# A change to a kernel

A Trainium2 kernel in raw Bass. Each change is traced through the code before it is run; then its result is given, and at the end why.

## The inputs

From the reference program:

~~~python
kernel_name = 'mk_conv_preact_d1_conv_nchw64_r2_faa51e'
_drawn_inputs = setup_inputs
def setup_inputs(seed: int=0):
    np.random.seed(seed)
    _w = jnp.asarray
    def _rec_inputs():
        import jax
        import jax.numpy as jnp
        _gk = jax.random.key(seed)
        x = 7.22e-05 + 1 * jax.random.normal(jax.random.fold_in(_gk, 1), (32, 32, 32, 32), jnp.float32)
        return x
    x = _rec_inputs()
    def _L0_conv_setup():
        import jax, jax.numpy as jnp
        import numpy as np
        PS = 8
        E = 8
        def patchify(x, ps):
            B, C, h, w = x.shape
            nv, nh = (h // ps, w // ps)
            xp = jnp.pad(x, ((0, 0), (0, 0), (1, 1), (1, 1)))
            k = ps + 2
            iv = jnp.arange(nv)[:, None] * ps + jnp.arange(k)[None, :]
            ih = jnp.arange(nh)[:, None] * ps + jnp.arange(k)[None, :]
            win = xp[:, :, iv[:, None, :, None], ih[None, :, None, :]]
            return win.reshape(B * nv * nh, C, k, k)
        def unpatchify(y, h, w, ps):
            y = y[:, :, 1:-1, 1:-1]
            nv, nh = (h // ps, w // ps)
            C = y.shape[1]
            p = y.reshape(-1, C, nv * nh, ps * ps)
            B = p.shape[0]
            p = p.transpose(0, 1, 3, 2)
            p = p.reshape(B, C, ps, ps, nv, nh)
            p = p.transpose(0, 1, 4, 2, 5, 3)
            return p.reshape(B, C, h, w)
        key = jax.random.key(seed)
        k1, k2, k3 = jax.random.split(key, 3)
        C = 32
        x = jax.random.normal(k1, (32, C, 32, 32), dtype=jnp.float32)
        Wg = jax.random.normal(k2, (C, E), dtype=jnp.float32) * 0.05
        bg = jnp.zeros((E,), dtype=jnp.float32)
        Wexp = jax.random.normal(k3, (E, C, C, 3, 3), dtype=jnp.float32) * 0.05
        bexp = jnp.zeros((E, C), dtype=jnp.float32)
        return {'x': x, 'Wg': Wg, 'bg': bg, 'Wexp': Wexp, 'bexp': bexp}
    _L0_conv_all = _L0_conv_setup()
    _L0_conv_in = {k: v for k, v in _L0_conv_all.items() if k in ('Wg', 'bg', 'Wexp', 'bexp')}
    del _L0_conv_all
    return {'x': x, 'L0_conv_Wg': _L0_conv_in['Wg'], 'L0_conv_bg': _L0_conv_in['bg'], 'L0_conv_Wexp': _L0_conv_in['Wexp'], 'L0_conv_bexp': _L0_conv_in['bexp']}
def setup_inputs(seed=0):
    import zlib
    import numpy as np
    out = dict(_drawn_inputs(seed))
    spreads = {'L0_conv_bg': (0.0, 0.1), 'L0_conv_bexp': (0.0, 0.8)}
    factors = {}
    for name, (base, spread) in spreads.items():
        noise = np.random.default_rng([zlib.crc32(name.encode()), seed]).standard_normal(out[name].shape)
        drawn = base * np.exp(spread * noise) if base else spread * noise
        out[name] = jnp.asarray(drawn.astype(out[name].dtype))
    for name, factor in factors.items():
        out[name] = (out[name] * factor).astype(out[name].dtype)
    return out
~~~

## The kernel

This version passes the check below.

~~~python
from contextlib import ExitStack
import concourse.bass as bass
from concourse import mybir
B, C, H, W = 32, 32, 32, 32
E, TAPS, PS = 8, 3, 8
NB = 5
NP = NB * NB
GI, GROUPS = 4, B // 4
GN = GI * NP
PIX = PS * PS
WIN = PS + 2
PITCH = NB * PS + 2
KROWS = PS * WIN
KC = TAPS * C + 1
NW = TAPS * C
WG = C // 16
PARTS = 3
LOT, LOTS = NB, NP // NB
CH = 5
CHUNKS = [(t, min(CH, NW - t)) for t in range(0, NW, CH)]
WARM_UP = 10
C_ID, C_OWN, C_PATCH, C_CODE, C_END = 0, 128, 256, 256 + NP, 384 + NP
ROUTING_AT = {0: "turn", 1: "logits", 6: "select"}
def group_order(has_next):
    chunks = [("chunk", c) for c in range(len(CHUNKS))] if has_next else []
    order = []
    for n in range(NP):
        order.append(("conv", n))
        if has_next and n in ROUTING_AT:
            order.append((ROUTING_AT[n],))
        if n > max(ROUTING_AT) and len(chunks) > 3:
            order.append(chunks.pop(0))
        if n >= LOT and n % LOT == 3:
            order.append(("blocks", n // LOT - 1))
    order.append(("blocks", LOTS - 1))
    order += chunks
    return order + [("channels", 0), ("channels", 1)]
def build(nc, x, wg, bg, wexp, bexp, consts, out):
    fp32, bf16 = mybir.dt.float32, mybir.dt.bfloat16
    ALU, ACT, AX = mybir.AluOpType, mybir.ActivationFunctionType, mybir.AxisListType
    with ExitStack() as ctx:
        def sb(name, shape, dt=fp32):
            return ctx.enter_context(nc.sbuf_tensor(name, shape, dt))
        def bank(name, banks=1):
            return ctx.enter_context(nc.psum_tensor(name, [128, 512 * banks], fp32))
        def sem(name):
            return ctx.enter_context(nc.semaphore(name))
        XG = [sb(f"XG{u}", [128, GN, KROWS]) for u in range(2)]
        WS = [sb(f"WS{u}", [128, GN, NW]) for u in range(2)]
        XR = [sb(f"XR{u}", [128, GI, 256]) for u in range(2)]
        XN = sb("XN", [128, PITCH * PITCH])
        WIND = sb("WIND", [128, NP * WIN * WIN])
        Y = sb("Y", [PIX, GI, NP * C])
        Z = [sb(f"Z{i}", [128, LOT, PIX]) for i in range(2)]
        KEPT = sb("KEPT", [64, GI, 4, C * 4])
        WP = sb("WP", [128, C, TAPS, KC], bf16)
        BT = sb("BT", [128, WG])
        CONST = sb("CONST", [128, C_END])
        IDB = sb("IDB", [128, 128], bf16)
        WGT = sb("WGT", [C, E])
        BG = sb("BG", [128, E])
        STATS = sb("STATS", [128, GROUPS, 12])
        MV = sb("MV", [128, GROUPS, 2])
        VAR, ROOT, RSTD, NEWT = (sb(n, [128, GROUPS]) for n in ("VAR", "ROOT", "RSTD", "NEWT"))
        SUMS = sb("SUMS", [128, NP])
        FEAT = [sb(f"FEAT{u}", [128, C]) for u in range(2)]
        FEATT = sb("FEATT", [C, GN])
        LOGIT, LMINUS, LEXP, LCODE = (sb(n, [128, E]) for n in ("LOGIT", "LMINUS", "LEXP", "LCODE"))
        LMAX, LSUM, LPICK, PROB = (sb(n, [128, 1]) for n in ("LMAX", "LSUM", "LPICK", "PROB"))
        HOT = sb("HOT", [128, 128], bf16)
        PSEL = sb("PSEL", [128, NP])
        HOTT = sb("HOTT", [128, GN], bf16)
        PB = [sb(f"PB{u}", [128, NP]) for u in range(2)]
        XALL = WS[1][:].rearrange("p n w -> p (n w)")[:, 0:GROUPS * H * W].rearrange("p (g f) -> p g f", g=GROUPS)
        XC = WIND[:, 0:H * W]
        ident = CONST[:, C_ID:C_ID + 128]
        WROW = WG * TAPS * KC
        spare = XG[1][:].rearrange("p n k -> p (n k)")
        WR = spare[:, 0:WG * C * 9]
        W0 = spare[:, 1024:1024 + WROW]
        WPART = spare[:, 2048:2048 + PARTS * WROW // 2].bitcast(bf16).rearrange("p (t f) -> p t f", t=PARTS)
        conv_bank = [bank(f"conv_bank{i}") for i in range(2)]
        chunk_bank = [bank(f"chunk_bank{i}") for i in range(2)]
        channels_bank = [bank(f"channels_bank{i}") for i in range(2)]
        blocks_bank = bank("blocks_bank", 2)
        parts_dram = nc.dram_tensor("weight_parts", (PARTS, 128, WROW), bf16).ap()
        windows_dram = [nc.dram_tensor(f"windows{u}", (GI * C * NP, WIN * WIN), fp32).ap() for u in range(2)]
        sums_dram = [nc.dram_tensor(f"sums{u}", (GI * C, NP), fp32).ap() for u in range(2)]
        x_loaded = [sem(f"x_loaded{g}") for g in range(GROUPS)]
        xc_loaded = sem("xc_loaded")
        w_loaded, bias_loaded, small_loaded = sem("w_loaded"), sem("bias_loaded"), sem("small_loaded")
        parts_split, parts_written, wp_loaded = sem("parts_split"), sem("parts_written"), sem("wp_loaded")
        pads_set = sem("pads_set")
        chain = sem("chain")
        var_ready, root_ready, normalised = sem("var_ready"), sem("root_ready"), sem("normalised")
        windows_ready, windows_written = sem("windows_ready"), sem("windows_written")
        sums_ready, sums_written, feat_loaded = sem("sums_ready"), sem("sums_written"), sem("feat_loaded")
        xg_loaded = [sem(f"xg_loaded{u}") for u in range(2)]
        residual_loaded = [sem(f"residual_loaded{u}") for u in range(2)]
        turned, feat_ready, logits_done = sem("turned"), sem("feat_ready"), sem("logits_done")
        centred, exp_done = sem("centred"), sem("exp_done")
        onehot_ready, select_done, select_copied = sem("onehot_ready"), sem("select_done"), sem("select_copied")
        chunk_done, chunk_copied = sem("chunk_done"), sem("chunk_copied")
        conv_done, z_ready = sem("conv_done"), sem("z_ready")
        blocks_done, blocks_copied = sem("blocks_done"), sem("blocks_copied")
        pool_go, pe_go, kept_ready = sem("pool_go"), sem("pe_go"), sem("kept_ready")
        channels_done, out_ready, out_stored = sem("channels_done"), sem("out_ready"), sem("out_stored")
        NCH = len(CHUNKS)
        x_rows = x.rearrange("(g b) c h w -> g (b c) (h w)", b=GI)
        x_rows_all = x.rearrange("b c h w -> (b c) (h w)")
        x_quarters = x.rearrange("b c (v r) w -> (c v) b (r w)", v=4)
        out_quarters = out.rearrange("b c (v r) w -> (c v) b (r w)", v=4)
        block = ctx.enter_context(nc.Block())
        @block.sync
        def _(sp):
            sp.dma_start(XALL[:, 0, :], x_rows[0]).then_inc(x_loaded[0], 16)
            sp.dma_start(WR, wexp.rearrange("e (g c) i h w -> (e g) (c i h w)", c=WG)).then_inc(w_loaded, 16)
            sp.dma_start(BT[:], bexp.rearrange("e (g c) -> (e g) c", c=WG)).then_inc(bias_loaded, 16)
            def write_windows(g, u):
                sp.wait_ge(windows_ready, g + 1)
                sp.dma_start(windows_dram[u].rearrange("(p k) w -> p (k w)", k=NP), WIND[:]
                             ).then_inc(windows_written, 16)
            def read_patches(u):
                for ky in range(TAPS):
                    sp.dma_start(XG[u][ky * C:(ky + 1) * C],
                                 windows_dram[u].rearrange("(n j) w -> j n w", j=C)[:, :, ky * WIN:ky * WIN + KROWS]
                                 ).then_inc(xg_loaded[u], 16)
            def quarters(g, u):
                sp.dma_start(XR[u][:], x_quarters[:, bass.ds(g * GI, GI), :]).then_inc(residual_loaded[u], 16)
            sp.wait_ge(pads_set, 3)
            write_windows(0, 0)
            sp.wait_ge(windows_written, 16)
            read_patches(0)
            for g in range(1, GROUPS):
                sp.dma_start(XALL[:, g, :], x_rows[g]).then_inc(x_loaded[g], 16)
            sp.wait_ge(parts_split, 1)
            sp.dma_start(parts_dram.rearrange("t p f -> p t f"), WPART).then_inc(parts_written, 16)
            sp.wait_ge(parts_written, 16)
            sp.wait_ge(pads_set, 4)
            sp.dma_start(WP[0:PARTS * E].rearrange("p c k m -> p (c k m)"),
                         parts_dram.rearrange("t (e g) f -> (t e) (g f)", g=16)).then_inc(wp_loaded, 16)
            quarters(0, 0)
            write_windows(1, 1)
            sp.wait_ge(pads_set, 5)
            def group(g, u, has_next, has_second, i):
                if has_next:
                    sp.wait_ge(windows_written, g * 16 + 32)
                if has_second:
                    sp.dma_start(XC, x_rows_all[bass.ds((g + 2) * GI * C, GI * C), :]).then_inc(xc_loaded, 16)
                if has_next:
                    read_patches(1 - u)
                    sp.wait_ge(out_stored, g * 32 + 16)
                    quarters(g + 1, 1 - u)
                if has_second:
                    write_windows(g + 2, u)
                for q in range(2):
                    sp.wait_ge(out_ready, g * 2 + q + 1)
                    sp.dma_start(out_quarters[:, bass.ds(g * GI + 2 * q, 2), :],
                                 XR[u][:, 2 * q:2 * q + 2, :]).then_inc(out_stored, 16)
            sp.sem_inc(out_stored, 16)
            with sp.Fori(0, 3) as i:
                for u in range(2):
                    group(i * 2 + u, u, True, True, i)
            group(6, 0, True, False, 3)
            group(7, 1, False, False, 3)
            sp.wait_ge(out_stored, 16 + 32 * GROUPS)
        @block.gpsimd
        def _(pool):
            pool.dma_start(CONST[:], consts).then_inc(small_loaded, 16)
            pool.dma_start(WGT[:], wg).then_inc(small_loaded, 16)
            pool.dma_start(BG[:], bass.AP(bg.tensor, 0, [[0, 128], [1, E]])).then_inc(small_loaded, 16)
            regions = [(XN[:], 0.0), (HOT[:], 0.0), (XG[0][TAPS * C:KC], 1.0), (WP[:], 0.0)]
            for n, (region, value) in enumerate(regions):
                nc.gpsimd.memset(region, value).then_inc(pads_set, 1)
                pool.wait_ge(pads_set, n + 1)
            def features(g, u):
                pool.wait_ge(sums_ready, g + 1)
                pool.sem_inc(pool_go, 1)
                pool.dma_start(sums_dram[u], SUMS[:]).then_inc(sums_written, 16)
                pool.wait_ge(sums_written, g * 16 + 16)
                pool.sem_inc(pool_go, 1)
                pool.dma_start(FEAT[u][0:GN], sums_dram[u].rearrange("p k -> (p k)").rearrange("(n j) -> n j", j=C)
                               ).then_inc(feat_loaded, 16)
            def crop(g):
                done = 0
                for lot in range(LOTS):
                    pool.wait_ge(blocks_copied, g * LOTS + lot + 1)
                    pool.sem_inc(pool_go, 1)
                    whole = (lot + 1) * LOT * C // NP
                    for b in range(GI):
                        kept = nc.gpsimd.tensor_copy(
                            bass.AP(KEPT, b * 16 * C + done * 4, [[GI * 16 * C, PIX], [4 * C, 4], [1, 4 * (whole - done)]]
                                    ).rearrange("p h (c v) -> p h c v", v=4),
                            bass.AP(Y, b * NP * C + done * NP,
                                    [[GI * NP * C, PIX], [1, 4], [NP, whole - done], [NB, 4]]))
                        if lot == LOTS - 1:
                            kept.then_inc(kept_ready, 1)
                    done = whole
            features(0, 0)
            features(1, 1)
            pool.wait_ge(parts_written, 16)
            nc.gpsimd.memset(XG[1][TAPS * C:KC], 1.0).then_inc(pads_set, 1)
            with pool.Fori(0, (GROUPS - 2) // 2) as i:
                for u in range(2):
                    pool.wait_ge(feat_loaded, (i * 2 + u) * 16 + 32)
                    pool.sem_inc(pool_go, 1)
                    features(i * 2 + u + 2, u)
                    crop(i * 2 + u)
            crop(GROUPS - 2)
            crop(GROUPS - 1)
        @block.vector
        def _(dve):
            steps = [0]
            def then_next(ins):
                steps[0] += 1
                ins.then_inc(chain, 1)
                dve.wait_ge(chain, steps[0])
            def restart_chain():
                dve.sem_clear(chain)
                steps[0] = 0
            def statistics(first, end, turn):
                for g in range(first, end):
                    dve.wait_ge(x_loaded[g], 16)
                    for h in range(2):
                        last = nc.vector.bn_stats(STATS[:, g, 6 * h:6 * h + 6], XALL[:, g, 512 * h:512 * (h + 1)])
                then_next(last)
                for g in range(first, end):
                    last = nc.vector.bn_aggr(MV[:, g, :], STATS[:, g, :])
                then_next(last)
                r, t, v = (a[:, first:end] for a in (RSTD, NEWT, VAR))
                nc.vector.tensor_scalar(v, MV[:, first:end, 1], 1e-5, None, ALU.add).then_inc(var_ready, 1)
                dve.wait_ge(root_ready, turn)
                then_next(nc.vector.reciprocal(r, ROOT[:, first:end]))
                then_next(nc.vector.tensor_tensor(t, r, r, ALU.mult))
                then_next(nc.vector.tensor_tensor(t, t, v, ALU.mult))
                then_next(nc.vector.tensor_scalar(t, t, -0.5, 1.5, ALU.mult, ALU.add))
                then_next(nc.vector.tensor_tensor(r, r, t, ALU.mult))
            def normalise(g, rows):
                inside = bass.AP(XN, PITCH + 1, [[PITCH * PITCH, 128], [PITCH, H], [1, W]])
                nc.vector.tensor_scalar(inside, rows.rearrange("p (h w) -> p h w", w=W),
                                        MV[:, bass.ds(g, 1), 0], RSTD[:, bass.ds(g, 1)],
                                        ALU.subtract, ALU.mult).then_inc(normalised, 1)
                dve.wait_ge(normalised, g + 1)
            def windows(g, first, end):
                size = NB * WIN * WIN
                for vi in range(first, end):
                    last = nc.vector.tensor_copy(
                        WIND[:, vi * size:(vi + 1) * size].rearrange("p (h r s) -> p h r s", h=NB, r=WIN),
                        bass.AP(XN, vi * PS * PITCH, [[PITCH * PITCH, 128], [PS, NB], [PITCH, WIN], [1, WIN]]))
                if end == NB:
                    last.then_inc(windows_ready, 1)
            def sums(g):
                dve.wait_ge(windows_ready, g + 1)
                if not isinstance(g, int) or g:
                    dve.wait_ge(sums_written, g * 16)
                nc.vector.tensor_reduce(SUMS[:], WIND[:].rearrange("p (k w) -> p k w", k=NP),
                                        AX.X, ALU.add).then_inc(sums_ready, 1)
            def split_weights():
                then_next(nc.vector.memset(W0, 0.0))
                dve.wait_ge(w_loaded, 16)
                raw = WR.rearrange("p (c i k x) -> p c k i x", c=WG, i=C, k=TAPS)
                w0 = W0.rearrange("p (c x m) -> p c x m", c=WG, x=TAPS)
                for kx in range(TAPS):
                    nc.vector.tensor_copy(w0[:, :, kx, 0:TAPS * C].rearrange("p c (k i) -> p c k i", k=TAPS),
                                          raw[:, :, :, :, kx])
                dve.wait_ge(bias_loaded, 16)
                then_next(nc.vector.tensor_copy(w0[:, :, 0, TAPS * C], BT[:]))
                then_next(nc.vector.tensor_copy(WPART[:, 0, :], W0))
                then_next(nc.vector.tensor_tensor(W0, W0, WPART[:, 0, :], ALU.subtract))
                then_next(nc.vector.tensor_copy(WPART[:, 1, :], W0))
                then_next(nc.vector.tensor_tensor(W0, W0, WPART[:, 1, :], ALU.subtract))
                nc.vector.tensor_copy(WPART[:, 2, :], W0).then_inc(parts_split, 1)
            def turn(g):
                dve.wait_ge(turned, g + 1)
                nc.vector.tensor_copy(FEATT[:], chunk_bank[0][0:C, 0:GN]).then_inc(feat_ready, 1)
            def routing(g):
                dve.wait_ge(logits_done, g + 1)
                then_next(nc.vector.scalar_tensor_tensor(LOGIT[0:GN], chunk_bank[0][0:GN, 128:128 + E],
                                                         1.0 / (WIN * WIN), BG[0:GN], ALU.mult, ALU.add))
                then_next(nc.vector.tensor_reduce(LMAX[0:GN], LOGIT[0:GN], AX.X, ALU.max))
                nc.vector.tensor_scalar(LMINUS[0:GN], LOGIT[0:GN], LMAX[0:GN], None,
                                        ALU.subtract).then_inc(centred, 1)
                dve.wait_ge(centred, g + 1)
                then_next(nc.vector.scalar_tensor_tensor(LCODE[0:GN], LMINUS[0:GN], 0.0,
                                                         CONST[0:GN, C_CODE:C_CODE + E], ALU.is_ge, ALU.mult))
                then_next(nc.vector.tensor_reduce(LPICK[0:GN], LCODE[0:GN], AX.X, ALU.min))
                nc.vector.tensor_scalar(HOT[0:GN], CONST[0:GN, C_CODE:C_CODE + 128], LPICK[0:GN], None, ALU.is_equal)
                dve.wait_ge(exp_done, g + 1)
                then_next(nc.vector.reciprocal(PROB[0:GN], LSUM[0:GN]))
                nc.vector.tensor_scalar(PSEL[0:GN], CONST[0:GN, C_PATCH:C_PATCH + NP], PROB[0:GN], None,
                                        ALU.mult).then_inc(onehot_ready, 1)
            def selection(g, u):
                dve.wait_ge(select_done, g + 1)
                nc.vector.tensor_copy(HOTT[:], chunk_bank[1][:, 0:GN])
                nc.vector.tensor_copy(PB[u][:], chunk_bank[1][:, 128:128 + NP]).then_inc(select_copied, 1)
            def weigh(g, u, lot):
                dve.wait_ge(conv_done, g * LOTS + lot + 1)
                prob = bass.AP(PB[u], lot * LOT, [[NP, 128], [1, LOT], [0, PIX]])
                nc.vector.scalar_tensor_tensor(Z[lot % 2][:],
                                               conv_bank[lot % 2][:, 0:LOT * PIX].rearrange("p (n s) -> p n s", s=PIX),
                                               0.0, prob, ALU.max, ALU.mult).then_inc(z_ready, 1)
            def residual(g, u, q, i):
                dve.wait_ge(residual_loaded[u], 16 * (i + 1))
                dve.wait_ge(channels_done, g * 2 + q + 1)
                cells = XR[u][:, 2 * q:2 * q + 2, :].rearrange("p b (r h s) -> p (b r) h s", h=4, s=PS)
                blocks = channels_bank[q][:].rearrange("p (h r s) -> p r h s", h=4, s=PS)
                nc.vector.tensor_tensor(cells, blocks, cells, ALU.add).then_inc(out_ready, 1)
            statistics(0, 1, 1)
            dve.wait_ge(pads_set, 2)
            normalise(0, XALL[:, 0, :])
            windows(0, 0, NB)
            sums(0)
            split_weights()
            dve.wait_ge(small_loaded, 16 * 3)
            nc.vector.tensor_copy(IDB[:], ident)
            turn(0)
            routing(0)
            selection(0, 0)
            statistics(1, GROUPS, 2)
            dve.wait_ge(windows_written, 16)
            normalise(1, XALL[:, 1, :])
            windows(1, 0, NB)
            sums(1)
            restart_chain()
            def group(g, u, has_next, has_second, i):
                if has_next:
                    turn(g + 1)
                    routing(g + 1)
                weigh(g, u, 0)
                if has_next:
                    selection(g + 1, 1 - u)
                if has_second:
                    dve.wait_ge(xc_loaded, g * 16 + 16)
                    normalise(g + 2, XC)
                weigh(g, u, 1)
                if has_second:
                    windows(g + 2, 0, NB)
                weigh(g, u, 2)
                if has_second:
                    sums(g + 2)
                for lot in range(3, LOTS):
                    weigh(g, u, lot)
                for q in range(2):
                    residual(g, u, q, i)
                restart_chain()
            with dve.Fori(0, 3) as i:
                for u in range(2):
                    group(i * 2 + u, u, True, True, i)
            group(6, 0, True, False, 3)
            group(7, 1, False, False, 3)
        @block.scalar
        def _(act):
            act.wait_ge(var_ready, 1)
            nc.scalar.activation(ROOT[:, 0:1], VAR[:, 0:1], ACT.Sqrt).then_inc(root_ready, 1)
            def exponent(g):
                act.wait_ge(centred, g + 1)
                nc.scalar.activation(LEXP[0:GN], LMINUS[0:GN], ACT.Exp, accum_out=LSUM[0:GN]).then_inc(exp_done, 1)
            def chunk(g, u, c):
                t, n = CHUNKS[c]
                act.wait_ge(chunk_done, g * NCH + c + 1)
                nc.scalar.copy(bass.AP(WS[u], t, [[GN * NW, KC], [1, n], [NW, GN]]),
                               chunk_bank[c % 2][0:KC, 0:n * GN].rearrange("p (t n) -> p t n", n=GN)
                               ).then_inc(chunk_copied, 1)
            def blocks(g, lot):
                act.wait_ge(blocks_done, g * LOTS + lot + 1)
                nc.scalar.copy(Y[:, :, lot * LOT * C:(lot + 1) * LOT * C].rearrange("p b (n c) -> p n b c", c=C),
                               blocks_bank[0:PIX, 0:LOT * 128].rearrange("p (n b c) -> p n b c", n=LOT, b=GI)
                               ).then_inc(blocks_copied, 1)
            exponent(0)
            for c in range(NCH):
                chunk(0, 0, c)
            act.wait_ge(var_ready, 2)
            nc.scalar.activation(ROOT[:, 1:], VAR[:, 1:], ACT.Sqrt).then_inc(root_ready, 1)
            def group(g, u, has_next):
                for step in group_order(has_next):
                    if step[0] == "select":
                        exponent(g + 1)
                    elif step[0] == "chunk":
                        chunk(g + 1, 1 - u, step[1])
                    elif step[0] == "blocks":
                        blocks(g, step[1])
            with act.Fori(0, 3) as i:
                for u in range(2):
                    group(i * 2 + u, u, True)
            group(6, 0, True)
            group(7, 1, False)
        @block.tensor
        def _(pe):
            def turn(g, u):
                pe.wait_ge(feat_loaded, g * 16 + 16)
                nc.tensor.transpose(chunk_bank[0][0:C, 0:GN], FEAT[u][0:GN, :], CONST[0:GN, C_ID:C_ID + GN]
                                    ).then_inc(turned, 1)
            def logits(g):
                pe.wait_ge(feat_ready, g + 1)
                nc.tensor.matmul(chunk_bank[0][0:GN, 128:128 + E], FEATT[:], WGT[:],
                                 start=True, stop=True).then_inc(logits_done, 1)
            def select(g):
                pe.wait_ge(onehot_ready, g + 1)
                nc.tensor.matmul(chunk_bank[1][:, 0:GN], HOT[0:GN, :], IDB[0:GN, 0:GN], start=True, stop=True)
                nc.tensor.matmul(chunk_bank[1][:, 128:128 + NP], CONST[0:GN, C_OWN:C_OWN + 128],
                                 PSEL[0:GN], start=True, stop=True).then_inc(select_done, 1)
            def chunk(g, c):
                t, n = CHUNKS[c]
                if c < 2:
                    pe.wait_ge(select_copied, g + 1)
                else:
                    pe.wait_ge(chunk_copied, g * NCH + c - 1)
                for j in range(n):
                    kx, co = divmod(t + j, C)
                    last = nc.tensor.matmul(chunk_bank[c % 2][0:KC, j * GN:(j + 1) * GN],
                                            WP[:, co, kx, :], HOTT[:], start=True, stop=True)
                last.then_inc(chunk_done, 1)
            def conv(u, n):
                for kx in range(TAPS):
                    for b in range(GI):
                        patch = b * NP + n
                        o = conv_bank[n // LOT % 2][b * C:(b + 1) * C, n % LOT * PIX:(n % LOT + 1) * PIX]
                        taps = bass.AP(XG[u], patch * KROWS + kx, [[GN * KROWS, KC], [WIN, PS], [1, PS]])
                        last = nc.tensor.matmul(o, WS[u][0:KC, patch, kx * C:(kx + 1) * C], taps,
                                                start=kx == 0, stop=kx == TAPS - 1)
                return last
            def blocks(g, lot):
                pe.wait_ge(z_ready, g * LOTS + lot + 1)
                if lot:
                    pe.wait_ge(blocks_copied, g * LOTS + lot)
                pe.sem_inc(pe_go, 1)
                for j in range(LOT):
                    last = nc.tensor.transpose(blocks_bank[0:PIX, j * 128:(j + 1) * 128], Z[lot % 2][:, j, :], ident)
                last.then_inc(blocks_done, 1)
            def channels(g, q):
                for b in range(2):
                    pe.wait_ge(kept_ready, g * GI + 2 * q + b + 1)
                    pe.sem_inc(pe_go, 1)
                    for hi in range(4):
                        at = (hi * 2 + b) * PIX
                        last = nc.tensor.transpose(channels_bank[q][:, at:at + PIX], KEPT[:, 2 * q + b, hi],
                                                   CONST[0:PIX, C_ID:C_ID + PIX])
                last.then_inc(channels_done, 1)
            pe.wait_ge(small_loaded, 16 * 3)
            turn(0, 0)
            logits(0)
            select(0)
            pe.wait_ge(wp_loaded, 16)
            for c in range(NCH):
                chunk(0, c)
            pe.wait_ge(xg_loaded[0], 16 * TAPS)
            dense = WP[:].rearrange("p c k m -> p (c k m)")[:, 0:512]
            for _ in range(WARM_UP):
                nc.tensor.matmul(channels_bank[0][:], IDB[:], dense, start=True, stop=True)
            def group(g, u, has_next, i):
                pe.wait_ge(chunk_copied, (g + 1) * NCH)
                pe.wait_ge(xg_loaded[u], 16 * TAPS * (i + 1))
                for step in group_order(has_next):
                    if step[0] == "conv":
                        last = conv(u, step[1])
                        if step[1] % LOT == LOT - 1:
                            last.then_inc(conv_done, 1)
                    elif step[0] == "turn":
                        turn(g + 1, 1 - u)
                    elif step[0] == "logits":
                        logits(g + 1)
                    elif step[0] == "select":
                        select(g + 1)
                    elif step[0] == "chunk":
                        chunk(g + 1, step[1])
                    elif step[0] == "blocks":
                        blocks(g, step[1])
                    else:
                        channels(g, step[1])
            with pe.Fori(0, 3) as i:
                for u in range(2):
                    group(i * 2 + u, u, True, i)
            group(6, 0, True, 3)
            group(7, 1, False, 3)
def constants():
    import numpy as np
    c = np.zeros((128, C_END), np.float32)
    c[:, C_ID:C_ID + 128] = np.eye(128)
    for b in range(GI):
        for n in range(NP):
            c[b * NP + n, C_OWN + b * C:C_OWN + (b + 1) * C] = 1.0
            c[b * NP + n, C_PATCH + n] = 1.0
    c[:, C_CODE:C_CODE + 128] = 1.0
    for part in range(PARTS):
        c[:, C_CODE + part * E:C_CODE + (part + 1) * E] = np.arange(E) - E
    return c
def kernel(x, L0_conv_Wg, L0_conv_bg, L0_conv_Wexp, L0_conv_bexp):
    import numpy as np
    import concourse.bacc as bacc
    from concourse.bass_utils import run_bass_kernel_spmd
    nc = bacc.Bacc("TRN2", target_bir_lowering=False, num_devices=1)
    given = {"x": x, "wg": L0_conv_Wg, "bg": L0_conv_bg, "wexp": L0_conv_Wexp, "bexp": L0_conv_bexp}
    arrays = {name: np.ascontiguousarray(a) for name, a in given.items()}
    arrays["consts"] = constants()
    args = [nc.dram_tensor(name, a.shape, mybir.dt.from_np(a.dtype), kind="ExternalInput").ap()
            for name, a in arrays.items()]
    out = nc.dram_tensor("out", (B, C, H, W), mybir.dt.float32, kind="ExternalOutput").ap()
    build(nc, *args, out)
    result = run_bass_kernel_spmd(nc, [arrays], core_ids=[0])
    return result.results[0]["out"]
~~~

## The check

Each version is built for the chip and then run in the instruction-level simulator with its race detector on. The run must end, and the outputs must be finite and agree with the reference within bounds. A version can fail by a data race, a semaphore race, a deadlock, NaN or inf, wrong values, a read of memory that it has not written, or a refusal by the build. The simulator fills memory that was never written with NaN and refuses most reads of bytes that still belong to an earlier tile.

## Change 1, to the kernel above

~~~diff
--- before.py
+++ after.py
@@ -20,7 +20,7 @@
 CHUNKS = [(t, min(CH, NW - t)) for t in range(0, NW, CH)]
 WARM_UP = 10
 C_ID, C_OWN, C_PATCH, C_CODE, C_END = 0, 128, 256, 256 + NP, 384 + NP
-ROUTING_AT = {0: "turn", 1: "logits", 6: "select"}
+ROUTING_AT = {4: "turn", 5: "logits", 9: "select"}
 def group_order(has_next):
     chunks = [("chunk", c) for c in range(len(CHUNKS))] if has_next else []
     order = []
@@ -30,6 +30,8 @@
             order.append((ROUTING_AT[n],))
         if n > max(ROUTING_AT) and len(chunks) > 3:
             order.append(chunks.pop(0))
+            if n % 5 == 4:
+                order.append(chunks.pop(0))
         if n >= LOT and n % LOT == 3:
             order.append(("blocks", n // LOT - 1))
     order.append(("blocks", LOTS - 1))
@@ -83,6 +85,7 @@
         chunk_bank = [bank(f"chunk_bank{i}") for i in range(2)]
         channels_bank = [bank(f"channels_bank{i}") for i in range(2)]
         blocks_bank = bank("blocks_bank", 2)
+        FIRST_BANKS = chunk_bank + conv_bank
         parts_dram = nc.dram_tensor("weight_parts", (PARTS, 128, WROW), bf16).ap()
         windows_dram = [nc.dram_tensor(f"windows{u}", (GI * C * NP, WIN * WIN), fp32).ap() for u in range(2)]
         sums_dram = [nc.dram_tensor(f"sums{u}", (GI * C, NP), fp32).ap() for u in range(2)]
@@ -90,11 +93,12 @@
         xc_loaded = sem("xc_loaded")
         w_loaded, bias_loaded, small_loaded = sem("w_loaded"), sem("bias_loaded"), sem("small_loaded")
         parts_split, parts_written, wp_loaded = sem("parts_split"), sem("parts_written"), sem("wp_loaded")
-        pads_set = sem("pads_set")
+        pads_set, ones_set, pool_chain = sem("pads_set"), sem("ones_set"), sem("pool_chain")
         chain = sem("chain")
         var_ready, root_ready, normalised = sem("var_ready"), sem("root_ready"), sem("normalised")
         windows_ready, windows_written = sem("windows_ready"), sem("windows_written")
         sums_ready, sums_written, feat_loaded = sem("sums_ready"), sem("sums_written"), sem("feat_loaded")
+        first_sums_written, first_feat_loaded = sem("first_sums_written"), sem("first_feat_loaded")
         xg_loaded = [sem(f"xg_loaded{u}") for u in range(2)]
         residual_loaded = [sem(f"residual_loaded{u}") for u in range(2)]
         turned, feat_ready, logits_done = sem("turned"), sem("feat_ready"), sem("logits_done")
@@ -116,6 +120,8 @@
             sp.dma_start(XALL[:, 0, :], x_rows[0]).then_inc(x_loaded[0], 16)
             sp.dma_start(WR, wexp.rearrange("e (g c) i h w -> (e g) (c i h w)", c=WG)).then_inc(w_loaded, 16)
             sp.dma_start(BT[:], bexp.rearrange("e (g c) -> (e g) c", c=WG)).then_inc(bias_loaded, 16)
+            for g in range(1, 5):
+                sp.dma_start(XALL[:, g, :], x_rows[g]).then_inc(x_loaded[g], 16)
             def write_windows(g, u):
                 sp.wait_ge(windows_ready, g + 1)
                 sp.dma_start(windows_dram[u].rearrange("(p k) w -> p (k w)", k=NP), WIND[:]
@@ -127,21 +133,13 @@
                                  ).then_inc(xg_loaded[u], 16)
             def quarters(g, u):
                 sp.dma_start(XR[u][:], x_quarters[:, bass.ds(g * GI, GI), :]).then_inc(residual_loaded[u], 16)
-            sp.wait_ge(pads_set, 3)
             write_windows(0, 0)
             sp.wait_ge(windows_written, 16)
             read_patches(0)
-            for g in range(1, GROUPS):
+            for g in range(5, GROUPS):
                 sp.dma_start(XALL[:, g, :], x_rows[g]).then_inc(x_loaded[g], 16)
-            sp.wait_ge(parts_split, 1)
-            sp.dma_start(parts_dram.rearrange("t p f -> p t f"), WPART).then_inc(parts_written, 16)
-            sp.wait_ge(parts_written, 16)
-            sp.wait_ge(pads_set, 4)
-            sp.dma_start(WP[0:PARTS * E].rearrange("p c k m -> p (c k m)"),
-                         parts_dram.rearrange("t (e g) f -> (t e) (g f)", g=16)).then_inc(wp_loaded, 16)
             quarters(0, 0)
             write_windows(1, 1)
-            sp.wait_ge(pads_set, 5)
             def group(g, u, has_next, has_second, i):
                 if has_next:
                     sp.wait_ge(windows_written, g * 16 + 32)
@@ -166,18 +164,31 @@
             sp.wait_ge(out_stored, 16 + 32 * GROUPS)
         @block.gpsimd
         def _(pool):
-            pool.dma_start(CONST[:], consts).then_inc(small_loaded, 16)
-            pool.dma_start(WGT[:], wg).then_inc(small_loaded, 16)
-            pool.dma_start(BG[:], bass.AP(bg.tensor, 0, [[0, 128], [1, E]])).then_inc(small_loaded, 16)
-            regions = [(XN[:], 0.0), (HOT[:], 0.0), (XG[0][TAPS * C:KC], 1.0), (WP[:], 0.0)]
-            for n, (region, value) in enumerate(regions):
-                nc.gpsimd.memset(region, value).then_inc(pads_set, 1)
-                pool.wait_ge(pads_set, n + 1)
+            steps = [0]
+            def then_next(ins):
+                steps[0] += 1
+                ins.then_inc(pool_chain, 1)
+                pool.wait_ge(pool_chain, steps[0])
+            def split_weights():
+                pool.wait_ge(pads_set, 1)
+                pool.wait_ge(w_loaded, 16)
+                raw = WR.rearrange("p (c i k x) -> p c k i x", c=WG, i=C, k=TAPS)
+                w0 = W0.rearrange("p (c x m) -> p c x m", c=WG, x=TAPS)
+                for kx in range(TAPS):
+                    nc.gpsimd.tensor_copy(w0[:, :, kx, 0:TAPS * C].rearrange("p c (k i) -> p c k i", k=TAPS),
+                                          raw[:, :, :, :, kx])
+                pool.wait_ge(bias_loaded, 16)
+                then_next(nc.gpsimd.tensor_copy(w0[:, :, 0, TAPS * C], BT[:]))
+                then_next(nc.gpsimd.tensor_copy(WPART[:, 0, :], W0))
+                then_next(nc.gpsimd.tensor_tensor(W0, W0, WPART[:, 0, :], ALU.subtract))
+                then_next(nc.gpsimd.tensor_copy(WPART[:, 1, :], W0))
+                then_next(nc.gpsimd.tensor_tensor(W0, W0, WPART[:, 1, :], ALU.subtract))
+                nc.gpsimd.tensor_copy(WPART[:, 2, :], W0).then_inc(parts_split, 1)
             def features(g, u):
                 pool.wait_ge(sums_ready, g + 1)
                 pool.sem_inc(pool_go, 1)
                 pool.dma_start(sums_dram[u], SUMS[:]).then_inc(sums_written, 16)
-                pool.wait_ge(sums_written, g * 16 + 16)
+                pool.wait_ge(sums_written, g * 16)
                 pool.sem_inc(pool_go, 1)
                 pool.dma_start(FEAT[u][0:GN], sums_dram[u].rearrange("p k -> (p k)").rearrange("(n j) -> n j", j=C)
                                ).then_inc(feat_loaded, 16)
@@ -196,13 +207,15 @@
                         if lot == LOTS - 1:
                             kept.then_inc(kept_ready, 1)
                     done = whole
-            features(0, 0)
+            split_weights()
+            pool.wait_ge(parts_split, 1)
+            nc.gpsimd.memset(XG[0][TAPS * C:KC], 1.0).then_inc(ones_set, 1)
             features(1, 1)
             pool.wait_ge(parts_written, 16)
-            nc.gpsimd.memset(XG[1][TAPS * C:KC], 1.0).then_inc(pads_set, 1)
+            nc.gpsimd.memset(XG[1][TAPS * C:KC], 1.0).then_inc(ones_set, 1)
             with pool.Fori(0, (GROUPS - 2) // 2) as i:
                 for u in range(2):
-                    pool.wait_ge(feat_loaded, (i * 2 + u) * 16 + 32)
+                    pool.wait_ge(feat_loaded, (i * 2 + u) * 16 + 16)
                     pool.sem_inc(pool_go, 1)
                     features(i * 2 + u + 2, u)
                     crop(i * 2 + u)
@@ -251,25 +264,12 @@
                     last.then_inc(windows_ready, 1)
             def sums(g):
                 dve.wait_ge(windows_ready, g + 1)
-                if not isinstance(g, int) or g:
-                    dve.wait_ge(sums_written, g * 16)
+                if isinstance(g, int) and g == 1:
+                    dve.wait_ge(first_sums_written, 16)
+                elif not isinstance(g, int):
+                    dve.wait_ge(sums_written, (g - 1) * 16)
                 nc.vector.tensor_reduce(SUMS[:], WIND[:].rearrange("p (k w) -> p k w", k=NP),
                                         AX.X, ALU.add).then_inc(sums_ready, 1)
-            def split_weights():
-                then_next(nc.vector.memset(W0, 0.0))
-                dve.wait_ge(w_loaded, 16)
-                raw = WR.rearrange("p (c i k x) -> p c k i x", c=WG, i=C, k=TAPS)
-                w0 = W0.rearrange("p (c x m) -> p c x m", c=WG, x=TAPS)
-                for kx in range(TAPS):
-                    nc.vector.tensor_copy(w0[:, :, kx, 0:TAPS * C].rearrange("p c (k i) -> p c k i", k=TAPS),
-                                          raw[:, :, :, :, kx])
-                dve.wait_ge(bias_loaded, 16)
-                then_next(nc.vector.tensor_copy(w0[:, :, 0, TAPS * C], BT[:]))
-                then_next(nc.vector.tensor_copy(WPART[:, 0, :], W0))
-                then_next(nc.vector.tensor_tensor(W0, W0, WPART[:, 0, :], ALU.subtract))
-                then_next(nc.vector.tensor_copy(WPART[:, 1, :], W0))
-                then_next(nc.vector.tensor_tensor(W0, W0, WPART[:, 1, :], ALU.subtract))
-                nc.vector.tensor_copy(WPART[:, 2, :], W0).then_inc(parts_split, 1)
             def turn(g):
                 dve.wait_ge(turned, g + 1)
                 nc.vector.tensor_copy(FEATT[:], chunk_bank[0][0:C, 0:GN]).then_inc(feat_ready, 1)
@@ -305,22 +305,24 @@
                 cells = XR[u][:, 2 * q:2 * q + 2, :].rearrange("p b (r h s) -> p (b r) h s", h=4, s=PS)
                 blocks = channels_bank[q][:].rearrange("p (h r s) -> p r h s", h=4, s=PS)
                 nc.vector.tensor_tensor(cells, blocks, cells, ALU.add).then_inc(out_ready, 1)
+            for n, region in enumerate((W0, XN[:], HOT[:], WP[:])):
+                nc.vector.memset(region, 0.0).then_inc(pads_set, 1)
             statistics(0, 1, 1)
-            dve.wait_ge(pads_set, 2)
+            dve.wait_ge(pads_set, 4)
             normalise(0, XALL[:, 0, :])
             windows(0, 0, NB)
             sums(0)
-            split_weights()
             dve.wait_ge(small_loaded, 16 * 3)
             nc.vector.tensor_copy(IDB[:], ident)
+            statistics(1, 2, 2)
             turn(0)
             routing(0)
             selection(0, 0)
-            statistics(1, GROUPS, 2)
             dve.wait_ge(windows_written, 16)
             normalise(1, XALL[:, 1, :])
             windows(1, 0, NB)
             sums(1)
+            statistics(2, GROUPS, 3)
             restart_chain()
             def group(g, u, has_next, has_second, i):
                 if has_next:
@@ -350,27 +352,43 @@
             group(7, 1, False, False, 3)
         @block.scalar
         def _(act):
-            act.wait_ge(var_ready, 1)
-            nc.scalar.activation(ROOT[:, 0:1], VAR[:, 0:1], ACT.Sqrt).then_inc(root_ready, 1)
+            def root(first, end, turn):
+                act.wait_ge(var_ready, turn)
+                nc.scalar.activation(ROOT[:, first:end], VAR[:, first:end], ACT.Sqrt).then_inc(root_ready, 1)
             def exponent(g):
                 act.wait_ge(centred, g + 1)
                 nc.scalar.activation(LEXP[0:GN], LMINUS[0:GN], ACT.Exp, accum_out=LSUM[0:GN]).then_inc(exp_done, 1)
-            def chunk(g, u, c):
+            def chunk(g, u, c, banks=chunk_bank):
                 t, n = CHUNKS[c]
                 act.wait_ge(chunk_done, g * NCH + c + 1)
                 nc.scalar.copy(bass.AP(WS[u], t, [[GN * NW, KC], [1, n], [NW, GN]]),
-                               chunk_bank[c % 2][0:KC, 0:n * GN].rearrange("p (t n) -> p t n", n=GN)
+                               banks[c % len(banks)][0:KC, 0:n * GN].rearrange("p (t n) -> p t n", n=GN)
                                ).then_inc(chunk_copied, 1)
             def blocks(g, lot):
                 act.wait_ge(blocks_done, g * LOTS + lot + 1)
                 nc.scalar.copy(Y[:, :, lot * LOT * C:(lot + 1) * LOT * C].rearrange("p b (n c) -> p n b c", c=C),
                                blocks_bank[0:PIX, 0:LOT * 128].rearrange("p (n b c) -> p n b c", n=LOT, b=GI)
                                ).then_inc(blocks_copied, 1)
+            act.dma_start(CONST[:], consts).then_inc(small_loaded, 16)
+            act.dma_start(WGT[:], wg).then_inc(small_loaded, 16)
+            act.dma_start(BG[:], bass.AP(bg.tensor, 0, [[0, 128], [1, E]])).then_inc(small_loaded, 16)
+            root(0, 1, 1)
+            act.wait_ge(parts_split, 1)
+            act.dma_start(parts_dram.rearrange("t p f -> p t f"), WPART).then_inc(parts_written, 16)
+            act.wait_ge(parts_written, 16)
+            act.wait_ge(pads_set, 4)
+            act.dma_start(WP[0:PARTS * E].rearrange("p c k m -> p (c k m)"),
+                          parts_dram.rearrange("t (e g) f -> (t e) (g f)", g=16)).then_inc(wp_loaded, 16)
+            act.wait_ge(sums_ready, 1)
+            act.dma_start(sums_dram[0], SUMS[:]).then_inc(first_sums_written, 16)
+            act.wait_ge(first_sums_written, 16)
+            act.dma_start(FEAT[0][0:GN], sums_dram[0].rearrange("p k -> (p k)").rearrange("(n j) -> n j", j=C)
+                          ).then_inc(first_feat_loaded, 16)
+            root(1, 2, 2)
             exponent(0)
             for c in range(NCH):
-                chunk(0, 0, c)
-            act.wait_ge(var_ready, 2)
-            nc.scalar.activation(ROOT[:, 1:], VAR[:, 1:], ACT.Sqrt).then_inc(root_ready, 1)
+                chunk(0, 0, c, FIRST_BANKS)
+            root(2, GROUPS, 3)
             def group(g, u, has_next):
                 for step in group_order(has_next):
                     if step[0] == "select":
@@ -387,7 +405,6 @@
         @block.tensor
         def _(pe):
             def turn(g, u):
-                pe.wait_ge(feat_loaded, g * 16 + 16)
                 nc.tensor.transpose(chunk_bank[0][0:C, 0:GN], FEAT[u][0:GN, :], CONST[0:GN, C_ID:C_ID + GN]
                                     ).then_inc(turned, 1)
             def logits(g):
@@ -399,15 +416,15 @@
                 nc.tensor.matmul(chunk_bank[1][:, 0:GN], HOT[0:GN, :], IDB[0:GN, 0:GN], start=True, stop=True)
                 nc.tensor.matmul(chunk_bank[1][:, 128:128 + NP], CONST[0:GN, C_OWN:C_OWN + 128],
                                  PSEL[0:GN], start=True, stop=True).then_inc(select_done, 1)
-            def chunk(g, c):
+            def chunk(g, c, banks=chunk_bank):
                 t, n = CHUNKS[c]
-                if c < 2:
+                if c < len(banks):
                     pe.wait_ge(select_copied, g + 1)
                 else:
-                    pe.wait_ge(chunk_copied, g * NCH + c - 1)
+                    pe.wait_ge(chunk_copied, g * NCH + c + 1 - len(banks))
                 for j in range(n):
                     kx, co = divmod(t + j, C)
-                    last = nc.tensor.matmul(chunk_bank[c % 2][0:KC, j * GN:(j + 1) * GN],
+                    last = nc.tensor.matmul(banks[c % len(banks)][0:KC, j * GN:(j + 1) * GN],
                                             WP[:, co, kx, :], HOTT[:], start=True, stop=True)
                 last.then_inc(chunk_done, 1)
             def conv(u, n):
@@ -437,13 +454,15 @@
                                                    CONST[0:PIX, C_ID:C_ID + PIX])
                 last.then_inc(channels_done, 1)
             pe.wait_ge(small_loaded, 16 * 3)
+            pe.wait_ge(first_feat_loaded, 16)
             turn(0, 0)
             logits(0)
             select(0)
             pe.wait_ge(wp_loaded, 16)
             for c in range(NCH):
-                chunk(0, c)
+                chunk(0, c, FIRST_BANKS)
             pe.wait_ge(xg_loaded[0], 16 * TAPS)
+            pe.wait_ge(ones_set, 2)
             dense = WP[:].rearrange("p c k m -> p (c k m)")[:, 0:512]
             for _ in range(WARM_UP):
                 nc.tensor.matmul(channels_bank[0][:], IDB[:], dense, start=True, stop=True)
@@ -456,6 +475,7 @@
                         if step[1] % LOT == LOT - 1:
                             last.then_inc(conv_done, 1)
                     elif step[0] == "turn":
+                        pe.wait_ge(feat_loaded, g * 16 + 16)
                         turn(g + 1, 1 - u)
                     elif step[0] == "logits":
                         logits(g + 1)
~~~

### Trace

1. Hunks in order.
- `ROUTING_AT` moves turn/logits/select from 0/1/6 to 4/5/9, and `group_order` gains an extra chunk at `n % 5 == 4`.
- `FIRST_BANKS` lists four PSUM banks for group 0's chunks.
- New semaphores are `ones_set`, `pool_chain`, `first_sums_written` and `first_feat_loaded`.
- SP loads x groups 1 to 4 early. It loses the weight DMAs and its waits on `pads_set` 3, 4 and 5.
- Pool takes `split_weights` and the two ones memsets. It loses `features(0,0)`, and its sums/feature counts drop by 16.
- DVE takes the memsets of W0, XN, HOT and WP. Statistics are split 0, 1, 2..7.
- ACT takes the constant loads, the weight DMAs, group 0's feature DMAs and three `root` calls.
- PE waits on `first_feat_loaded` and `ones_set`, and uses the four banks. The `feat_loaded` wait moves out of `turn`.

2. Are the chunks all emitted? `NW` is 96 and `CH` is 5, giving 20 chunks. From n=10: four chunks by n=13, six by 14, twelve by 19, sixteen by 23. At n=24 the length is 4, so one pop leaves 3 and the extra pop leaves 2. The tail adds those 2. All 20 appear in order, and ACT and PE use the same list.

3. Does the prologue make progress?
- Pool's `split_weights` needs `pads_set` 1 (the W0 memset) and the SP loads.
- ACT runs `root(0,1,1)`, waits `parts_split`, writes the parts, waits `pads_set` 4, loads WP, then waits `sums_ready` 1. DVE reaches that without needing anything later from ACT.
- DVE's `statistics(1, 2, 2)` needs root 2, which ACT issues after the FEAT DMA.
- `turn(0)`, `routing(0)` and `selection(0)` meet PE's three steps and ACT's `exponent(0)`.
- `statistics(2, GROUPS, 3)` needs root 3, which ACT issues after 20 chunk copies. PE's chunks need only `select_copied` and `wp_loaded`.
- `ones_set` 2 needs `features(1,1)`, hence `sums(1)`, which precedes the third statistics.
The prologue has no cycle.

4. Do the shifted counts match? `features(1,1)` brings `sums_written` to 16 and waits `g * 16` = 16. `features(2,0)` brings it to 32 and waits 32. `feat_loaded` is 16 after group 1's features. PE's turn for g=0 waits 16 and for g=5 waits 96, after six loads. DVE's `sums(2)` waits `(g - 1) * 16` = 16 and `sums(1)` waits `first_sums_written` 16. They agree.

5. Who writes the moved bytes? WR occupies floats 0..575 of the spare area, W0 1024..1605 and WPART 2048..2920, all disjoint. The W0 memset precedes Pool's copies through `pads_set` 1. The dependent Pool steps wait on `pool_chain`, and every operand is in SBUF, so no PSUM rule is touched. WP's memset precedes its DMA through ACT's wait for 4. XG row 96 is covered for both buffers by PE's `ones_set` wait.
Can `read_patches(1)` overwrite WPART early? It follows `windows_ready` 2, which follows `turn(0)`, which follows the FEAT DMA that ACT issued after `parts_written`. That is ordered.

6. Are the four banks sound? Chunks 0..3 wait `select_copied` 1, and chunk 4 waits `chunk_copied` 1, since 4+1-4 is 1. Chunk 19 waits 16, so the copy of chunk 15, in the same bank, is done. Group 0's convs start after `chunk_copied` 20.

7. Which ordering did the removed `sp.wait_ge(pads_set, 5)` carry? Pool's fifth increment followed `features(1, 1)`, which waits `sums_ready` 2. So SP knew that `sums(1)` had read WIND before issuing the load into `XC`, which is `WIND[:, 0:H * W]`. Now SP waits only `windows_written` 32 in group 0. That follows `windows_ready` 2, not the `tensor_reduce`. No remaining wait of SP passes through `sums_ready` 2, so the XC DMA and the reduction's read of WIND are unordered. In time the reduction is likely finished: about 2500 elements per partition, started alongside a 1.28 MB store that XC must wait out. This is a genuine missing edge, though its timing does not force an overlap. For later trips, `out_ready` of the previous group follows the sums and supplies the order.

8. Does the new routing position keep the engines moving in the steady state? Take g=0, u=0.
- DVE: `turn(1)`, then `routing(1)`, and only then `weigh(0, 0, 0)`. `routing(1)` contains `dve.wait_ge(exp_done, g + 1)` with its g=1, so it waits for 2. `exponent(0)` supplied 1.
- ACT issues `exponent(1)` at the `"select"` step, now after n=9. The list holds `("blocks", 0)` at n=8, since 8 ≥ 5 and 8 % 5 == 3. So ACT meets `blocks(0, 0)` first and waits `blocks_done` 1.
- PE runs convs 0..4, turn, conv 5, logits, convs 6..8, then `blocks(0, 0)`: `pe.wait_ge(z_ready, 1)`.
- `z_ready` 1 comes only from `weigh(0, 0, 0)` on DVE.

9. Can anything break that ring? DVE waits for ACT's exponent, ACT waits for PE's block transposes, PE waits for DVE's weigh, and DVE's weigh sits behind the exponent wait. Each engine's waits are taken in program order. `exp_done` has no other incrementer, nor has `z_ready` or `blocks_done`. In the old order select came at n=6, ahead of blocks at n=8, so the exponent ran first. The new value 9 reverses these two on ACT. The ring closes on every schedule, in the first trip of the loop.

10. Do other places add to it? SP waits `out_ready` 1 and Pool waits `blocks_copied` 1, so both stall behind the ring and neither can free it.

11. Weighing. The ring of step 9 is certain whatever the timing, and no output is ever stored. The unordered pair in step 7 lies slightly earlier in the program and might be reported first, but by duration its accesses probably do not coincide. The forecast is a hang in group 0, with a data race on WIND as the second possibility.

Verdict before the run: it deadlocks (chance of passing: 2 in 100).

### Result

The version failed with a data race.

~~~text
RaceCondition: Single-core race (core 0)
WRITE(WIND) without proper synchronization with prior op READ(WIND) which is DVE instruction #48, but this WRITE is only synchronized with DVE instructions through #47. The current op is SDMA packets on HWDGE queue of SP (qSPDynamicHW) engines 0,1,2,3,4,5,6,7,8,9,10,11,12,13,14,15 (#16 on engine 0).
Prior Instruction I-505 : DVE TensorReduce wait:S[first_sums_written]>=16 out=[dt.float32@SUMS_set:[[25, 128], [1, 25]]] in=[dt.float32@WIND_set:[[2500, 128], [100, 25], [1, 100]]] op=AluOpType.add axis=AxisListType.X  update:S[sums_ready]++1
Current Instruction I-94 :  SP DMACopy out=[dt.float32@WIND_set:[[2500, 128], [1, 1024]], R64[SP_bcreg0_lo:SP_bcreg0_hi]] in=[dt.float32@x_set:R[SP_tmp_92][[1024, 128], [1, 1024]], R64[SP_bcreg0_lo:SP_bcreg0_hi]] queue=qSPDynamicHW mode=Copy oob_is_err=True cce_op=AluOpType.bypass single_packet=False ant_dge_precooked=True  update:S[xc_loaded]+=16
~~~

## Trying a fix

Step 7 found it: the WRITE is SP's XC load, the READ `sums(1)`'s TensorReduce, DVE #48; SP knows DVE only through #47. SP needs `sums_ready` 2. Step 9's hang remains behind it, so ACT's `exponent` must move to the "logits" step, ahead of `blocks(g, 0)`.

~~~diff
--- before.py
+++ after.py
@@ -141,4 +141,5 @@
             quarters(0, 0)
             write_windows(1, 1)
+            sp.wait_ge(sums_ready, 2)
             def group(g, u, has_next, has_second, i):
                 if has_next:
@@ -392,5 +393,5 @@
             def group(g, u, has_next):
                 for step in group_order(has_next):
-                    if step[0] == "select":
+                    if step[0] == "logits":
                         exponent(g + 1)
                     elif step[0] == "chunk":
~~~

The new wait orders the first XC load after `sums(1)`; `sums_ready` 3 needs that load, so it cannot come before the wait. With `exponent(g + 1)` at the "logits" step, ACT feeds `routing` before waiting on `blocks_done`, while PE keeps select at 9 and chunks from 10. The later feature and bank counts agree on recount. The main risk is another fault in the loop, which has not run yet. Chance of passing: 88 in 100.

The patched version passed the check.

The pass shows no race or hang left under the check; the patched version was not run on a chip. It cures the pair by ordering the first XC load after the reduction, an order that the kernel before the change had too. Neither hunk was tested alone, so the ring stays unproven by a run. "The main risk is another fault in the loop, which has not run yet" is inexact: the refused load is in SP's loop.

## Why change 1 failed

The rule comes from the message: the write must be synchronised with the prior read. Before the change, SP's deleted wait on Pool's fifth memset carried that order.

The Trainium skill's architecture overview calls unsynchronised concurrent access to the same memory a real hazard. Here the 1.28 MB store probably outlasts the 2500-element reduction, so damage on a chip is unlikely, but no wait rules it out.

The trace in hindsight. Step 7 named the exact pair and the lost wait, then discounted it: "its timing does not force an overlap". Step 11 ranked it below the ring on "by duration its accesses probably do not coincide". It was assumed, unchecked, that the race detector needs overlap in time. It compares synchronisation, and by that rule the missing edge is as certain as the ring.

Order of meeting also showed in the code. The XC load needs only `windows_written` 32, which depends on no instruction of the ring, so it is issued before or despite the stall. A hang is known only once nothing can proceed.

The ring of steps 8 and 9 stands in the code, though no run shows it. The patched version lacks it: ACT now meets `exponent(g + 1)` at the "logits" step, n=5, ahead of `blocks(g, 0)` at n=8. The counts in steps 2, 4, 5 and 6 recount correctly.

Step 10 names the wrong waits: in group 0 SP would stop first at `windows_ready` 3 in `write_windows(g + 2, u)`, and Pool at `sums_ready` 3 in `features(i * 2 + u + 2, u)`. Both lie behind `weigh(0, 0, 0)` on DVE, so its conclusion that neither can free the ring stands.

Two smaller statements are inexact and change nothing. Step 1 says that Pool takes the two ones memsets and DVE that of W0; each engine had them before. Step 3 says that PE's chunks need only `select_copied` and `wp_loaded`; from chunk 4 on they also need `chunk_copied`, as step 6 counts.

To carry over. When a removed wait's count was raised by an instruction that had itself waited on other work, find a path that replaces each order it carried between two accesses to the same bytes, at least one of them a write. Rank a missing path between instructions of two different engines as certain under this race detector, ahead of a stall that its instructions do not depend on, whatever the durations suggest.
